# Unpadded operand planes with trimmed edge taps, a two-piece hand-off of the C plane to the matmuls, and the flag that selects the second weight pass

A Trainium2 kernel in raw Bass, reviewed for correctness before it was run.

## The reference

~~~python
import numpy as np
import jax
import jax.numpy as jnp
def _softmax(x, axis=-1):
    return jax.nn.softmax(x, axis=axis)
def _gelu(x):
    return jax.nn.gelu(x, approximate=True)
def _silu(x):
    return jax.nn.silu(x)
def _sigmoid(x):
    return jax.nn.sigmoid(x)
def _layernorm(x, axis=-1, eps=1e-05):
    m = jnp.mean(x, axis=axis, keepdims=True)
    v = jnp.var(x, axis=axis, keepdims=True)
    return (x - m) / jnp.sqrt(v + eps)
def _scatter_add(tgt, idx, src, axis=0):
    return tgt.at[idx].add(src)
def _segment_sum(src, seg, n):
    return jax.ops.segment_sum(src, seg, n)
kernel_name = 'mk_conv_preact_d1_conv_nchw256_r2_d849b3'
def setup_inputs(seed: int=0):
    np.random.seed(seed)
    _w = jnp.asarray
    def _rec_inputs():
        import jax
        import jax.numpy as jnp
        _gk = jax.random.key(seed)
        x = -0.0002091 + 1 * jax.random.normal(jax.random.fold_in(_gk, 1), (32, 128, 56, 56), jnp.float32)
        return x
    x = _rec_inputs()
    def _L0_conv_setup():
        import jax, jax.numpy as jnp
        import numpy as np
        THRESHOLD = 0.05
        def _quantize(weight, Wp, Wn):
            max_val = jnp.max(jnp.abs(weight))
            safe_max = jnp.where(max_val > 0, max_val, jnp.ones_like(max_val))
            w_norm = jnp.where(max_val > 0, weight / safe_max, weight)
            delta = THRESHOLD * jnp.max(jnp.abs(w_norm))
            tern = jnp.where(w_norm > delta, 1.0, jnp.where(w_norm < -delta, -1.0, 0.0)).astype(weight.dtype)
            wq = jnp.where(tern > 0, Wp[0] * tern, jnp.where(tern < 0, Wn[0] * tern, tern))
            return wq
        key = jax.random.key(seed)
        k1, k2, k3 = jax.random.split(key, 3)
        x = jax.random.normal(k1, (32, 128, 56, 56), dtype=jnp.float32)
        weight = jax.random.normal(k2, (128, 128, 3, 3), dtype=jnp.float32) * 0.05
        bias = jax.random.normal(k3, (128,), dtype=jnp.float32) * 0.01
        Wp = jnp.ones((1,), dtype=jnp.float32)
        Wn = jnp.ones((1,), dtype=jnp.float32)
        return {'x': x, 'weight': weight, 'bias': bias, 'Wp': Wp, 'Wn': Wn}
    _L0_conv_all = _L0_conv_setup()
    _L0_conv_in = {k: v for k, v in _L0_conv_all.items() if k in ('weight', 'bias', 'Wp', 'Wn')}
    del _L0_conv_all
    return {'x': x, 'L0_conv_weight': _L0_conv_in['weight'], 'L0_conv_bias': _L0_conv_in['bias'], 'L0_conv_Wp': _L0_conv_in['Wp'], 'L0_conv_Wn': _L0_conv_in['Wn']}
def reference(x, L0_conv_weight, L0_conv_bias, L0_conv_Wp, L0_conv_Wn):
    import jax
    import jax.numpy as jnp
    def _L0_conv_ref(x, weight, bias, Wp, Wn):
        import jax, jax.numpy as jnp
        import numpy as np
        THRESHOLD = 0.05
        def _quantize(weight, Wp, Wn):
            max_val = jnp.max(jnp.abs(weight))
            safe_max = jnp.where(max_val > 0, max_val, jnp.ones_like(max_val))
            w_norm = jnp.where(max_val > 0, weight / safe_max, weight)
            delta = THRESHOLD * jnp.max(jnp.abs(w_norm))
            tern = jnp.where(w_norm > delta, 1.0, jnp.where(w_norm < -delta, -1.0, 0.0)).astype(weight.dtype)
            wq = jnp.where(tern > 0, Wp[0] * tern, jnp.where(tern < 0, Wn[0] * tern, tern))
            return wq
        wq = _quantize(weight, Wp, Wn)
        out = jax.lax.conv_general_dilated(x, wq, window_strides=(1, 1), padding=((1, 1), (1, 1)), lhs_dilation=(1, 1), rhs_dilation=(1, 1), dimension_numbers=('NCHW', 'OIHW', 'NCHW'), feature_group_count=1)
        return out + bias[None, :, None, None]
    def _gn(v, G=32, eps=1e-05):
        B_, C_, H_, W_ = v.shape
        g = v.reshape(B_, G, C_ // G, H_, W_)
        m = jnp.mean(g, axis=(2, 3, 4), keepdims=True)
        s = jnp.var(g, axis=(2, 3, 4), keepdims=True)
        return ((g - m) / jnp.sqrt(s + eps)).reshape(v.shape)
    def _ln_c(v, eps=1e-06):
        m = jnp.mean(v, axis=1, keepdims=True)
        s = jnp.var(v, axis=1, keepdims=True)
        return (v - m) / jnp.sqrt(s + eps)
    def _ln_t(v, eps=1e-05):
        m = jnp.mean(v, axis=-1, keepdims=True)
        s = jnp.var(v, axis=-1, keepdims=True)
        return (v - m) / jnp.sqrt(s + eps)
    def _to_tokens(v):
        B_, C_, H_, W_ = v.shape
        return v.reshape(B_, C_, H_ * W_).transpose(0, 2, 1)
    def _from_tokens(t, like):
        B_, C_, H_, W_ = like.shape
        return t.transpose(0, 2, 1).reshape(B_, C_, H_, W_)
    x = x + _L0_conv_ref(_gn(x), L0_conv_weight, L0_conv_bias, L0_conv_Wp, L0_conv_Wn)
    return x
_drawn_inputs = setup_inputs
def setup_inputs(seed=0):
    import zlib
    import numpy as np
    out = dict(_drawn_inputs(seed))
    spreads = {}
    factors = {'L0_conv_bias': 174.019}
    for name, (base, spread) in spreads.items():
        noise = np.random.default_rng([zlib.crc32(name.encode()), seed]).standard_normal(out[name].shape)
        drawn = base * np.exp(spread * noise) if base else spread * noise
        out[name] = jnp.asarray(drawn.astype(out[name].dtype))
    for name, factor in factors.items():
        out[name] = (out[name] * factor).astype(out[name].dtype)
    return out
~~~

## The kernel before

This version passed the check below.

~~~python
from contextlib import ExitStack
import concourse.bass as bass
from concourse import mybir
P = 128
GROUPS = 32
EPS = 1e-5
THRESHOLD = 0.05
NORM_SCALE = 256.0
X_BUFS = 4
HALVES = 2
C, D, A, B = range(4)
EVEN, ODD = range(2)
HI, LO = range(2)
PSUM_BANK = 512
WARM_UP = 11
ALU = mybir.AluOpType
ACT = mybir.ActivationFunctionType
F16 = mybir.dt.float16
F32 = mybir.dt.float32
I32 = mybir.dt.int32
AX_X = mybir.AxisListType.X
def conv_preact_kernel(nc, x, weight, bias, wp, wn, out):
    N_IMG, CH, H, W = x.shape
    TAPS = 3
    PAIRS = H // 2
    ROWS = PAIRS // HALVES
    COLS = ROWS * W
    ROWS0 = PSUM_BANK // W
    PW = W + 2
    GROUP_N = CH // GROUPS * H * W
    assert CH == P and weight.shape == (P, P, TAPS, TAPS) and PAIRS % HALVES == 0
    assert N_IMG % X_BUFS == 0 and N_IMG >= 2 * X_BUFS
    assert ROWS0 < ROWS and (ROWS - ROWS0) * W < PSUM_BANK - 2
    x_dram = x.rearrange("n c h w -> n c (h w)")
    out_dram = out.rearrange("n c h w -> n c (h w)")
    with ExitStack() as ctx:
        def sb(name, shape, dt=F32):
            return ctx.enter_context(nc.sbuf_tensor(name, shape, dt))
        def sem(name):
            return ctx.enter_context(nc.semaphore(name))
        x_sb = [sb(f"x{b}", [P, H, W]) for b in range(X_BUFS)]
        plane = [[sb(f"plane{b}_{j}", [P, PAIRS, W]) for j in range(4)] for b in range(2)]
        parts = sb("parts", [P, 2, 4, 2, PAIRS, PW], F16)
        c_sb = sb("c_sb", [P, HALVES, ROWS, W])
        d_sb = sb("d_sb", [P, HALVES, ROWS, W])
        y_sb = [sb(f"y{b}", [P, H, W]) for b in range(2)]
        junk = sb("junk", [P, H * W], F16)
        w_raw = y_sb[1][:].rearrange("p h w -> p (h w)")[:, 0:P * TAPS * TAPS]
        w_pos = sb("w_pos", [P, P, TAPS, TAPS], F16)
        w_neg = sb("w_neg", [P, P, TAPS, TAPS], F16)
        w_sum = sb("w_sum", [P, TAPS, P], F16)
        w_mid = sb("w_mid", [P, TAPS, P], F16)
        w_comb = sb("w_comb", [P, 4, TAPS, P], F16)
        w_lhsT = sb("w_lhsT", [P, 4, TAPS, P], F16)
        ident = sb("ident", [P, P], F16)
        group_mean = sb("group_mean", [P, P])
        w_absmax = sb("w_absmax", [P, 1])
        w_max = sb("w_max", [P, 1])
        w_consts = sb("w_consts", [P, 8])
        bias_sb = sb("bias_sb", [P, 1])
        wp_sb = sb("wp_sb", [P, 1])
        wn_sb = sb("wn_sb", [P, 1])
        equal = sb("equal", [P, 1])
        differ = sb("differ", [1, 1], I32)
        no_bias = sb("no_bias", [P, 1])
        root_of_zero = sb("root_of_zero", [P, 1])
        out_scale = sb("out_scale", [P, 2, 2])
        sums = sb("sums", [P, X_BUFS, 2])
        negmean = sb("negmean", [P, X_BUFS])
        neg2mean = sb("neg2mean", [P, X_BUFS])
        mean = sb("mean", [P, X_BUFS])
        var_eps = sb("var_eps", [P, X_BUFS])
        std = sb("std", [P, X_BUFS])
        rstd0 = sb("rstd0", [P, X_BUFS])
        newton = sb("newton", [P, X_BUFS])
        norm_scale = sb("norm_scale", [P, X_BUFS])
        rows_ps = [[ctx.enter_context(nc.psum_tensor(f"{name}_rows{h}", [P, 2 * PSUM_BANK], F32))
                    for name in ("even", "odd")] for h in range(HALVES)]
        FIRST_COL = PSUM_BANK - ROWS0 * W
        var_ps = rows_ps[0][EVEN][:, 2 * PSUM_BANK - 2:2 * PSUM_BANK - 1]
        mean_ps = rows_ps[0][EVEN][:, 2 * PSUM_BANK - 1:2 * PSUM_BANK]
        first_mean_ps = rows_ps[1][ODD][:, 2 * PSUM_BANK - 1:2 * PSUM_BANK]
        def product_ps(h, odd, r0=0, r1=ROWS):
            return rows_ps[h][odd][:, FIRST_COL + r0 * W:FIRST_COL + r1 * W].rearrange("p (r w) -> p r w", w=W)
        x_loaded = [sem(f"x_loaded{b}") for b in range(X_BUFS)]
        prev_loaded = [sem(f"prev_loaded{b}") for b in range(X_BUFS)]
        residual_added = [[sem(f"residual_added{b}_{h}") for h in range(HALVES)] for b in range(2)]
        y_stored = [[sem(f"y_stored{b}_{h}") for h in range(HALVES)] for b in range(2)]
        w_loaded = sem("w_loaded")
        scalars_loaded = sem("scalars_loaded")
        consts_step = sem("consts_step")
        consts_ready = sem("consts_ready")
        w_max_local = sem("w_max_local")
        w_max_ready = sem("w_max_ready")
        w_step = sem("w_step")
        flag_ready = sem("flag_ready")
        scale_ready = sem("scale_ready")
        pads_zeroed = sem("pads_zeroed")
        w_comb_ready = sem("w_comb_ready")
        w_turned = sem("w_turned")
        w_ready = sem("w_ready")
        sum_ready = sem("sum_ready")
        first_mean_summed = sem("first_mean_summed")
        negmean_ready = sem("negmean_ready")
        sumsq_ready = sem("sumsq_ready")
        summed = sem("summed")
        var_ready = sem("var_ready")
        std_ready = sem("std_ready")
        rstd_ready = sem("rstd_ready")
        newton_ready = sem("newton_ready")
        scale_of_x_ready = sem("scale_of_x_ready")
        edges_ready = sem("edges_ready")
        plane_ready = [sem(f"plane_ready{j}") for j in range(4)]
        hi_ready = [sem(f"hi_ready{j}") for j in range(4)]
        lo_ready = [sem(f"lo_ready{j}") for j in range(4)]
        product_done = [sem(f"product_done{j}") for j in range(4)]
        c_ready = sem("c_ready")
        d_ready = sem("d_ready")
        even_done = sem("even_done")
        last_residual = sem("last_residual")
        odd_done = sem("odd_done")
        def wait(eng, s, value):
            if not (isinstance(value, int) and value <= 0):
                eng.wait_ge(s, value)
        class Image:
            def __init__(self, q, j):
                self.buf = j % X_BUFS
                self.turn = q + j // X_BUFS
                self.pair = j % 2
                self.q, self.j = q, j
            def count(self, per=1, plus=0):
                return self.q * (per * X_BUFS) + (self.j * per + plus)
            def pair_turns(self, per, plus=0):
                return self.q * (per * X_BUFS // 2) + (self.j // 2 * per + plus)
            def half(self, h, per=1, plus=0):
                return self.count(HALVES * per, h * per + plus)
        def slots(p, eng, emit):
            q0 = p * N_IMG // X_BUFS
            def edge_slot(k):
                emit(*[Image(q0, k + d) if 0 <= k + d < N_IMG else None for d in range(-1, 3)])
            for k in range(-1, 2):
                edge_slot(k)
            with eng.Fori(q0, q0 + N_IMG // X_BUFS - 1) as q:
                for j in range(2, X_BUFS + 2):
                    emit(*[Image(q, j + d) for d in range(-1, 3)])
            for k in range(N_IMG - X_BUFS + 2, N_IMG + 1):
                edge_slot(k)
        def turned_ps(j):
            return rows_ps[j // 2][j % 2][:, 0:TAPS * P]
        def b_slice(img):
            return slice(img.buf, img.buf + 1)
        def part(img, j, which):
            return parts[:, img.pair, j, which, :, 1:W + 1]
        block = ctx.enter_context(nc.Block())
        @block.sync
        def _(sp):
            sp.dma_start(w_raw, weight.rearrange("o i h w -> o (i h w)")).then_inc(w_loaded, 16)
            sp.dma_start(bias_sb[:], bias.rearrange("(c a) -> c a", a=1)).then_inc(scalars_loaded, 16)
            sp.dma_start(wp_sb[:], wp.rearrange("(a b) -> a b", a=1).broadcast_to([P, 1])).then_inc(scalars_loaded, 16)
            sp.dma_start(wn_sb[:], wn.rearrange("(a b) -> a b", a=1).broadcast_to([P, 1])).then_inc(scalars_loaded, 16)
            def run(p):
                def half_of(t, h):
                    return t[:, 2 * ROWS * h:2 * ROWS * (h + 1), :].rearrange("p h w -> p (h w)")
                def in_dram(t, img, h):
                    return t[img.count(plus=-p * N_IMG)][:, h * 2 * COLS:(h + 1) * 2 * COLS]
                def residuals(img, plus):
                    return img.pair_turns(16, plus - 16 * p * (img.pair == (N_IMG - 1) % 2))
                def load(img, h):
                    wait(sp, residual_added[img.pair][h], residuals(img, 16 - 16 * (X_BUFS // 2)))
                    sp.dma_start(half_of(x_sb[img.buf], h), in_dram(x_dram, img, h)).then_inc(x_loaded[img.buf], 16)
                def store(img, h, last):
                    if last:
                        sp.wait_ge(even_done, img.half(h, 1, 1))
                        sp.wait_ge(odd_done, img.half(h, 1, 1))
                    else:
                        sp.wait_ge(residual_added[img.pair][h], residuals(img, 16))
                    sp.dma_start(in_dram(out_dram, img, h), half_of(y_sb[img.pair], h)).then_inc(y_stored[img.pair][h], 16)
                def load_first_output(img):
                    for s in plane_ready + [edges_ready, sumsq_ready]:
                        sp.wait_ge(s, img.count(plus=1))
                    for h in range(HALVES):
                        sp.dma_start(half_of(x_sb[img.buf], h), in_dram(out_dram, img, h)).then_inc(prev_loaded[img.buf], 16)
                def emit(prev, now, nxt, far):
                    if nxt and not now:
                        load(nxt, 0)
                        load(nxt, 1)
                    if far:
                        load(far, 0)
                        load(far, 1)
                    if prev:
                        store(prev, 0, last=not now)
                        store(prev, 1, last=not now)
                    if p and nxt:
                        load_first_output(nxt)
                slots(p, sp, emit)
                for b in range(2):
                    for h in range(HALVES):
                        sp.wait_ge(y_stored[b][h], (p + 1) * N_IMG // 2 * 16)
            run(0)
            sp.wait_ge(flag_ready, 1)
            with sp.If(sp.value_load(differ[0:1, 0:1], min_val=0, max_val=1) != 0):
                run(1)
        @block.gpsimd
        def _(pool):
            nc.gpsimd.memset(group_mean[:], -1.0 / GROUP_N).then_inc(consts_step, 1)
            nc.gpsimd.memset(ident[:], 0.0).then_inc(consts_step, 1)
            pool.wait_ge(consts_step, 2)
            per = P // GROUPS
            g = group_mean[:].rearrange("p (g c) -> p g c", c=per)
            nc.gpsimd.affine_select(out=g, in_=g, compare_op=ALU.is_ge, fill=0.0, base=0,
                                    pattern=[[-per, GROUPS], [0, per]], channel_multiplier=1).then_inc(consts_step, 1)
            nc.gpsimd.affine_select(out=ident[:], in_=ident[:], compare_op=ALU.not_equal, fill=1.0, base=0,
                                    pattern=[[-1, P]], channel_multiplier=1).then_inc(consts_ready, 1)
            pool.wait_ge(consts_step, 3)
            nc.gpsimd.affine_select(out=g, in_=g, compare_op=ALU.is_ge, fill=0.0, base=per - 1,
                                    pattern=[[per, GROUPS], [0, per]], channel_multiplier=-1).then_inc(consts_ready, 1)
            pool.wait_ge(w_max_local, 1)
            nc.gpsimd.partition_all_reduce(w_max[:], w_absmax[:], P, bass.bass_isa.ReduceOp.max).then_inc(w_max_ready, 1)
            def run(p):
                def difference(img, j):
                    pool.wait_ge(x_loaded[img.buf], img.turn * 32 + 32)
                    wait(pool, lo_ready[j], img.count(plus=-1))
                    xs, u = x_sb[img.buf], plane[img.pair][j]
                    even, odd = xs[:, 0:H:2, :], xs[:, 1:H:2, :]
                    o, a, b = {D: (u[:], odd, even),
                               A: (u[:, 1:, :], odd[:, 0:PAIRS - 1, :], odd[:, 1:, :]),
                               B: (u[:, 0:PAIRS - 1, :], even[:, 0:PAIRS - 1, :], even[:, 1:, :])}[j]
                    nc.gpsimd.tensor_tensor(o, a, b, ALU.subtract).then_inc(plane_ready[j], 1)
                def add_residual(img, h):
                    written = img.half(h, 1, 1)
                    loaded = (img.turn - N_IMG // X_BUFS) * 32 + 32
                    if not isinstance(written, int):
                        written, loaded = pool.to_reg(written), pool.to_reg(loaded)
                    pool.wait_ge(consts_ready, 2)
                    pool.wait_ge(even_done, written)
                    pool.wait_ge(odd_done, written)
                    if p:
                        pool.wait_ge(prev_loaded[img.buf], loaded)
                    y, r = (t[:, 2 * ROWS * h:2 * ROWS * (h + 1), :].rearrange("p h w -> p (h w)")
                            for t in (y_sb[img.pair], x_sb[img.buf]))
                    pool.dma_start(y, r, accum_op=ALU.add).then_inc(residual_added[img.pair][h], 16)
                def add_last_residual(img, h):
                    if p:
                        pool.wait_ge(prev_loaded[img.buf], (img.turn - N_IMG // X_BUFS) * 32 + 32)
                    for odd, t, ready in ((1, c_sb, c_ready), (0, d_sb, d_ready)):
                        pool.wait_ge(ready, img.half(h, 1, 1))
                        first = 2 * ROWS * h + odd
                        nc.gpsimd.tensor_tensor(t[:, h], t[:, h], x_sb[img.buf][:, first:first + 2 * ROWS - 1:2, :],
                                                ALU.add).then_inc(last_residual, 1)
                def emit(prev, now, nxt, far):
                    if now and not nxt:
                        add_residual(prev, 1)
                        add_last_residual(now, 0)
                        add_last_residual(now, 1)
                    elif prev and now:
                        add_residual(prev, 1)
                    if nxt:
                        difference(nxt, D)
                        difference(nxt, A)
                        difference(nxt, B)
                    if now and nxt:
                        add_residual(now, 0)
                slots(p, pool, emit)
            run(0)
            pool.wait_ge(flag_ready, 1)
            with pool.If(pool.value_load(differ[0:1, 0:1], min_val=0, max_val=1) != 0):
                run(1)
        @block.scalar
        def _(act):
            act.wait_ge(pads_zeroed, 1)
            nc.scalar.activation(root_of_zero[:], no_bias[:], ACT.Sqrt)
            def run(p):
                def copy_c(img, h):
                    if p == 0:
                        act.wait_ge(scale_ready, 1)
                        act.wait_ge(scalars_loaded, 48)
                    act.wait_ge(product_done[C], img.half(h, 1, 1))
                    wait(act, odd_done, img.half(h, 1, -1))
                    nc.scalar.activation(c_sb[:, h], product_ps(h, EVEN), ACT.Identity,
                                         bias=(no_bias if p else bias_sb)[:, 0:1],
                                         scale=out_scale[:, p, 0:1]).then_inc(c_ready, 1)
                def make_hi(img, j):
                    act.wait_ge(scale_of_x_ready, img.count(plus=1))
                    act.wait_ge(plane_ready[j], img.count(plus=1))
                    if j in (A, B):
                        act.wait_ge(edges_ready, img.count(plus=1))
                    wait(act, product_done[j], img.count(HALVES, -HALVES))
                    nc.scalar.activation(part(img, j, HI), plane[img.pair][j][:], ACT.Copy,
                                         scale=norm_scale[:, b_slice(img)]).then_inc(hi_ready[j], 1)
                def sum_x(img):
                    act.wait_ge(x_loaded[img.buf], img.turn * 32 + 32)
                    wait(act, sumsq_ready, img.count())
                    nc.scalar.activation(junk[:], x_sb[img.buf][:].rearrange("p h w -> p (h w)"), ACT.Copy,
                                         accum_out=sums[:, (img.buf - 1) % X_BUFS, 1:2]).then_inc(sum_ready, 1)
                def take_mean(img, first):
                    if first:
                        act.wait_ge(first_mean_summed, 2 * p + img.j + 1)
                    else:
                        act.wait_ge(summed, img.count())
                        act.wait_ge(var_ready, img.count())
                    b, ps = b_slice(img), first_mean_ps if first else mean_ps
                    nc.scalar.activation(neg2mean[:, b], ps, ACT.Copy, scale=2.0)
                    nc.scalar.activation(mean[:, b], ps, ACT.Copy, scale=-1.0)
                    nc.scalar.activation(negmean[:, b], ps, ACT.Copy).then_inc(negmean_ready, 1)
                def edges(img):
                    act.wait_ge(negmean_ready, img.count(plus=1))
                    b = b_slice(img)
                    for j in (A, B):
                        wait(act, lo_ready[j], img.count(plus=-1))
                    xs, u = x_sb[img.buf], plane[img.pair]
                    nc.scalar.activation(u[A][:, 0, :], xs[:, 1, :], ACT.Identity, bias=mean[:, b], scale=-1.0)
                    nc.scalar.activation(u[B][:, PAIRS - 1, :], xs[:, H - 2, :], ACT.Identity,
                                         bias=negmean[:, b]).then_inc(edges_ready, 1)
                def sum_squares(img):
                    act.wait_ge(negmean_ready, img.count(plus=1))
                    act.wait_ge(sum_ready, img.count(plus=1))
                    nc.scalar.activation(junk[:], x_sb[img.buf][:].rearrange("p h w -> p (h w)"), ACT.Square,
                                         bias=negmean[:, b_slice(img)],
                                         accum_out=sums[:, img.buf, 0:1]).then_inc(sumsq_ready, 1)
                def root(img):
                    act.wait_ge(var_ready, img.count(plus=1))
                    nc.scalar.activation(std[:, b_slice(img)], var_eps[:, b_slice(img)], ACT.Sqrt).then_inc(std_ready, 1)
                def emit(prev, now, nxt, far):
                    first_slot, second_slot = not now and not prev, now and not prev
                    if now:
                        make_hi(now, A)
                    if first_slot:
                        sum_x(nxt)
                    if second_slot:
                        copy_c(now, 0)
                        make_hi(now, B)
                    if first_slot or second_slot:
                        take_mean(nxt, True)
                    if first_slot:
                        sum_squares(nxt)
                        edges(nxt)
                    elif nxt:
                        edges(nxt)
                        sum_squares(nxt)
                    if now and not second_slot:
                        copy_c(now, 0)
                        make_hi(now, B)
                    if now:
                        if far:
                            sum_x(far)
                        copy_c(now, 1)
                    if nxt:
                        root(nxt)
                    if now and far:
                        take_mean(far, False)
                    if nxt:
                        make_hi(nxt, C)
                        make_hi(nxt, D)
                    if first_slot:
                        sum_x(far)
                slots(p, act, emit)
            run(0)
            act.wait_ge(flag_ready, 1)
            with act.If(act.value_load(differ[0:1, 0:1], min_val=0, max_val=1) != 0):
                run(1)
        @block.vector
        def _(dve):
            nc.vector.memset(no_bias[:], 0.0).then_inc(pads_zeroed, 1)
            nc.vector.memset(parts[:].rearrange("p b j s r w -> p (b j s r) w")[:, :, 0:PW:PW - 1], 0.0).then_inc(pads_zeroed, 1)
            steps = [0]
            def step(ins):
                steps[0] += 1
                ins.then_inc(w_step, 1)
                dve.wait_ge(w_step, steps[0])
            dve.wait_ge(w_loaded, 16)
            pos = w_pos[:].rearrange("p c h w -> p (c h w)")
            neg = w_neg[:].rearrange("p c h w -> p (c h w)")
            nc.vector.tensor_reduce(w_absmax[:], w_raw, AX_X, ALU.max, apply_absolute_value=True).then_inc(w_max_local, 1)
            dve.wait_ge(scalars_loaded, 48)
            nc.vector.tensor_tensor(differ[:], wp_sb[0:1, :], wn_sb[0:1, :], ALU.is_equal).then_inc(flag_ready, 1)
            nc.vector.tensor_scalar(out_scale[:, 0, 0:1], wp_sb[:], 1.0 / NORM_SCALE, None, ALU.mult)
            nc.vector.tensor_scalar(out_scale[:, 0, 1:2], wp_sb[:], -1.0 / NORM_SCALE, None, ALU.mult)
            nc.vector.tensor_scalar(out_scale[:, 1, 0:1], wn_sb[:], -1.0 / NORM_SCALE, None, ALU.mult)
            nc.vector.tensor_scalar(out_scale[:, 1, 1:2], wn_sb[:], 1.0 / NORM_SCALE, None, ALU.mult).then_inc(scale_ready, 1)
            nc.vector.tensor_tensor(equal[:], wp_sb[:], wn_sb[:], ALU.not_equal)
            dve.wait_ge(w_max_ready, 1)
            col = [w_consts[:, i:i + 1] for i in range(6)]
            step(nc.vector.tensor_scalar(col[0], w_max[:], 0.0, None, ALU.is_equal))
            step(nc.vector.tensor_tensor(col[1], w_max[:], col[0], ALU.add))
            step(nc.vector.reciprocal(col[2], col[1]))
            nc.vector.tensor_scalar(w_raw, w_raw, col[2], None, ALU.mult)
            step(nc.vector.tensor_scalar(col[3], w_max[:], col[2], THRESHOLD, ALU.mult, ALU.mult))
            step(nc.vector.tensor_scalar(col[4], col[3], -1.0, None, ALU.mult))
            step(nc.vector.tensor_scalar(neg, w_raw, col[4], equal[:], ALU.is_lt, ALU.mult))
            step(nc.vector.scalar_tensor_tensor(pos, w_raw, col[3], neg, ALU.is_gt, ALU.subtract))
            nc.vector.tensor_scalar(neg, w_raw, col[4], None, ALU.is_lt)
            def combine(p):
                w = [(w_neg if p else w_pos)[:, :, kh, :].rearrange("p c k -> p k c") for kh in range(TAPS)]
                wait(dve, w_turned, 4 * p)
                step(nc.vector.tensor_tensor(w_sum[:], w[0], w[2], ALU.add))
                step(nc.vector.tensor_scalar(w_sum[:], w_sum[:], 0.5, None, ALU.mult))
                step(nc.vector.tensor_scalar(w_mid[:], w[1], 0.5, None, ALU.mult))
                nc.vector.tensor_tensor(w_comb[:, C], w_sum[:], w_mid[:], ALU.add)
                nc.vector.tensor_tensor(w_comb[:, D], w_mid[:], w_sum[:], ALU.subtract)
                nc.vector.tensor_scalar(w_comb[:, A], w[0], 1.0, None, ALU.mult)
                nc.vector.tensor_scalar(w_comb[:, B], w[2], -1.0, None, ALU.mult).then_inc(w_comb_ready, 1)
            def run(p):
                def turned_weights(js):
                    for j in js:
                        wait(dve, product_done[j], p * N_IMG * HALVES)
                        dve.wait_ge(w_turned, 4 * p + j + 1)
                        nc.vector.tensor_copy(w_lhsT[:, j].rearrange("p k c -> p (k c)"), turned_ps(j)).then_inc(w_ready, 1)
                def sum_plane(img):
                    dve.wait_ge(negmean_ready, img.count(plus=1))
                    wait(dve, lo_ready[C], img.count(plus=-1))
                    xs = x_sb[img.buf]
                    nc.vector.scalar_tensor_tensor(plane[img.pair][C][:], xs[:, 0:H:2, :], neg2mean[:, b_slice(img)],
                                                   xs[:, 1:H:2, :], ALU.add, ALU.add).then_inc(plane_ready[C], 1)
                def variance(img):
                    dve.wait_ge(summed, img.count(plus=1))
                    by = (NORM_SCALE / 2) ** -2
                    nc.vector.tensor_scalar(var_eps[:, b_slice(img)], var_ps, -by, EPS * by,
                                            ALU.mult, ALU.add).then_inc(var_ready, 1)
                def first_rstd(img):
                    b = b_slice(img)
                    dve.wait_ge(std_ready, img.count(plus=1))
                    nc.vector.reciprocal(rstd0[:, b], std[:, b]).then_inc(rstd_ready, 1)
                def newton_factor(img):
                    b = b_slice(img)
                    dve.wait_ge(rstd_ready, img.count(plus=1))
                    nc.vector.scalar_tensor_tensor(newton[:, b], rstd0[:, b], var_eps[:, b], rstd0[:, b],
                                                   ALU.mult, ALU.mult).then_inc(newton_ready, 1)
                def scale_of_x(img):
                    b = b_slice(img)
                    dve.wait_ge(newton_ready, img.count(plus=1))
                    nc.vector.scalar_tensor_tensor(norm_scale[:, b], newton[:, b], 3.0, rstd0[:, b], ALU.subtract,
                                                   ALU.mult, reverse0=True).then_inc(scale_of_x_ready, 1)
                def make_lo(img, j):
                    dve.wait_ge(hi_ready[j], img.count(plus=1))
                    nc.vector.scalar_tensor_tensor(part(img, j, LO), plane[img.pair][j][:], norm_scale[:, b_slice(img)],
                                                   part(img, j, HI), ALU.mult, ALU.subtract).then_inc(lo_ready[j], 1)
                def y_rows(img, h, odd):
                    first = 2 * ROWS * h + odd
                    return y_sb[img.pair][:, first:first + 2 * ROWS - 1:2, :]
                def copy_d(img, h):
                    dve.wait_ge(product_done[D], img.half(h, 1, 1))
                    wait(dve, even_done, img.half(h, 1, -1))
                    nc.vector.tensor_scalar(d_sb[:, h], product_ps(h, ODD), out_scale[:, p, 1:2],
                                            (no_bias if p else bias_sb)[:, 0:1], ALU.mult, ALU.add).then_inc(d_ready, 1)
                def output_rows(img, h, odd, last=False):
                    prod, other, ready, done = ((A, d_sb, d_ready, even_done), (B, c_sb, c_ready, odd_done))[odd]
                    dve.wait_ge(product_done[prod], img.half(h, 1, 1))
                    dve.wait_ge(ready, img.half(h, 1, 1))
                    if last:
                        dve.wait_ge(last_residual, 2 * HALVES * p + 2 * h + (1 if odd else 2))
                    wait(dve, y_stored[img.pair][h], img.pair_turns(16))
                    nc.vector.scalar_tensor_tensor(y_rows(img, h, odd), product_ps(h, odd), out_scale[:, p, 0:1],
                                                   other[:, h], ALU.mult, ALU.add).then_inc(done, 1)
                def emit(prev, now, nxt, far):
                    first_slot = not now and not prev
                    if prev:
                        output_rows(prev, 1, ODD, last=not now)
                    if now:
                        make_lo(now, A)
                        copy_d(now, 0)
                        make_lo(now, B)
                        output_rows(now, 0, EVEN, last=not nxt)
                    if nxt:
                        sum_plane(nxt)
                        if first_slot:
                            turned_weights((0, 1))
                        variance(nxt)
                        first_rstd(nxt)
                        newton_factor(nxt)
                        scale_of_x(nxt)
                        if first_slot:
                            turned_weights((2, 3))
                    if now:
                        copy_d(now, 1)
                        output_rows(now, 0, ODD, last=not nxt)
                    if nxt:
                        make_lo(nxt, C)
                        make_lo(nxt, D)
                    if now:
                        output_rows(now, 1, EVEN, last=not nxt)
                slots(p, dve, emit)
            combine(0)
            run(0)
            with dve.If(dve.value_load(differ[0:1, 0:1], min_val=0, max_val=1) != 0):
                combine(1)
                run(1)
        @block.tensor
        def _(pe):
            def run(p):
                def turn_weights():
                    pe.wait_ge(w_comb_ready, p + 1)
                    for s in (even_done, odd_done):
                        wait(pe, s, p * N_IMG * HALVES)
                    for j in range(4):
                        for kw in range(TAPS):
                            ins = nc.tensor.matmul(turned_ps(j)[:, kw * P:(kw + 1) * P], w_comb[:, j, kw, :], ident[:],
                                                   start=True, stop=True)
                        ins.then_inc(w_turned, 1)
                def warm_up():
                    for _ in range(WARM_UP):
                        nc.tensor.matmul(rows_ps[1][EVEN][:, PSUM_BANK:PSUM_BANK + TAPS * P], ident[:],
                                         w_comb[:, C].rearrange("p k c -> p (k c)"), start=True, stop=True)
                def sum_first_mean(img):
                    pe.wait_ge(sum_ready, img.count(plus=1))
                    wait(pe, negmean_ready, img.count())
                    nc.tensor.matmul(first_mean_ps, group_mean[:], sums[:, (img.buf - 1) % X_BUFS, 1:2],
                                     start=True, stop=True).then_inc(first_mean_summed, 1)
                def sum_groups(img, after):
                    pe.wait_ge(sumsq_ready, img.count(plus=1))
                    wait(pe, var_ready, img.count())
                    if after:
                        pe.wait_ge(sum_ready, after.count(plus=1))
                        pe.wait_ge(negmean_ready, after.count())
                    n = 2 if after else 1
                    nc.tensor.matmul(rows_ps[0][EVEN][:, 2 * PSUM_BANK - 2:2 * PSUM_BANK - 2 + n], group_mean[:],
                                     sums[:, img.buf, 0:n], start=True, stop=True).then_inc(summed, 1)
                def multiply(img, h, prod):
                    if h == 0:
                        pe.wait_ge(lo_ready[prod], img.count(plus=1))
                    if prod in (C, D):
                        wait(pe, {C: even_done, D: odd_done}[prod], img.half(h, 1, -1))
                    else:
                        pe.wait_ge({A: c_ready, B: d_ready}[prod], img.half(h, 1, 1))
                    odd = prod in (D, B)
                    for kw in range(TAPS):
                        for which in (HI, LO):
                            first, last = (kw, which) == (0, HI), (kw, which) == (TAPS - 1, LO)
                            for r0, r1 in ((0, ROWS0), (ROWS0, ROWS)):
                                ins = nc.tensor.matmul(product_ps(h, odd, r0, r1), w_lhsT[:, prod, kw, :],
                                                       parts[:, img.pair, prod, which, h * ROWS + r0:h * ROWS + r1, kw:kw + W],
                                                       start=first and prod in (C, D), stop=last,
                                                       skip_group_check=prod in (A, B))
                    ins.then_inc(product_done[prod], 1)
                def emit(prev, now, nxt, far):
                    first_slot, second_slot = not now and not prev, now and not prev
                    if first_slot:
                        wait(pe, odd_done, nxt.half(0))
                        wait(pe, even_done, nxt.half(0))
                        sum_first_mean(nxt)
                        turn_weights()
                        sum_groups(nxt, None)
                        warm_up()
                    if second_slot:
                        pe.wait_ge(w_ready, 4 * p + 4)
                        pe.wait_ge(pads_zeroed, 2)
                    if now:
                        pe.wait_ge(var_ready, now.count(plus=1))
                        if prev and nxt:
                            pe.wait_ge(negmean_ready, nxt.count(plus=1))
                        multiply(now, 0, C)
                        multiply(now, 0, D)
                        if second_slot:
                            sum_first_mean(nxt)
                        multiply(now, 1, C)
                        multiply(now, 0, A)
                        if second_slot:
                            pe.wait_ge(negmean_ready, nxt.count(plus=1))
                        multiply(now, 1, D)
                        if second_slot:
                            multiply(now, 0, B)
                        if nxt:
                            pe.wait_ge(even_done, now.half(0, 1, 1))
                            sum_groups(nxt, far)
                        if not second_slot:
                            multiply(now, 0, B)
                        multiply(now, 1, A)
                        multiply(now, 1, B)
                slots(p, pe, emit)
            pe.wait_ge(consts_ready, 2)
            run(0)
            pe.wait_ge(flag_ready, 1)
            with pe.If(pe.value_load(differ[0:1, 0:1], min_val=0, max_val=1) != 0):
                run(1)
_INS = ['x', 'L0_conv_weight', 'L0_conv_bias', 'L0_conv_Wp', 'L0_conv_Wn']
def kernel(**inputs):
    import numpy as _np
    import concourse.bacc as _bacc
    from concourse import mybir as _mybir
    from concourse.bass_utils import run_bass_kernel_spmd as _run
    nc = _bacc.Bacc("TRN2", target_bir_lowering=False, num_devices=1)
    arrays, args = {}, []
    for name in _INS:
        a = _np.ascontiguousarray(inputs[name])
        arrays[f"in_{name}_dram"] = a
        args.append(nc.dram_tensor(f"in_{name}_dram", a.shape, _mybir.dt.from_np(a.dtype), kind="ExternalInput").ap())
    shape = inputs['x'].shape
    args.append(nc.dram_tensor("out_0_dram", shape, _mybir.dt.float32, kind="ExternalOutput").ap())
    conv_preact_kernel(nc, *args)
    r = _run(nc, [arrays], core_ids=[0])
    return r.results[0]["out_0_dram"]
~~~

## The change

The change drops the two zero columns around each fp16 operand row. The left and right taps instead run on 55 columns, inside an accumulation that the full-width centre tap opens and closes, so the pad memset and its wait go away. The C plane is split and handed over in two pieces, so that the first half's matmuls can begin after 14 row pairs rather than 28. The comparison of Wp and Wn is set so that equal scales use one ternary pass and only unequal scales take the second pass.

~~~diff
--- before.py
+++ after.py
@@ -9,8 +9,9 @@
 X_BUFS = 4
 HALVES = 2
 C, D, A, B = range(4)
 EVEN, ODD = range(2)
+CUTS = (2, 1, 1, 1)
 HI, LO = range(2)
 PSUM_BANK = 512
 WARM_UP = 11
 ALU = mybir.AluOpType
@@ -25,9 +26,8 @@
     PAIRS = H // 2
     ROWS = PAIRS // HALVES
     COLS = ROWS * W
     ROWS0 = PSUM_BANK // W
-    PW = W + 2
     GROUP_N = CH // GROUPS * H * W
     assert CH == P and weight.shape == (P, P, TAPS, TAPS) and PAIRS % HALVES == 0
     assert N_IMG % X_BUFS == 0 and N_IMG >= 2 * X_BUFS
     assert ROWS0 < ROWS and (ROWS - ROWS0) * W < PSUM_BANK - 2
@@ -39,9 +39,9 @@
         def sem(name):
             return ctx.enter_context(nc.semaphore(name))
         x_sb = [sb(f"x{b}", [P, H, W]) for b in range(X_BUFS)]
         plane = [[sb(f"plane{b}_{j}", [P, PAIRS, W]) for j in range(4)] for b in range(2)]
-        parts = sb("parts", [P, 2, 4, 2, PAIRS, PW], F16)
+        parts = sb("parts", [P, 2, 4, 2, PAIRS, W], F16)
         c_sb = sb("c_sb", [P, HALVES, ROWS, W])
         d_sb = sb("d_sb", [P, HALVES, ROWS, W])
         y_sb = [sb(f"y{b}", [P, H, W]) for b in range(2)]
         junk = sb("junk", [P, H * W], F16)
@@ -94,9 +94,9 @@
         w_max_ready = sem("w_max_ready")
         w_step = sem("w_step")
         flag_ready = sem("flag_ready")
         scale_ready = sem("scale_ready")
-        pads_zeroed = sem("pads_zeroed")
+        zero_ready = sem("zero_ready")
         w_comb_ready = sem("w_comb_ready")
         w_turned = sem("w_turned")
         w_ready = sem("w_ready")
         sum_ready = sem("sum_ready")
@@ -148,10 +148,15 @@
         def turned_ps(j):
             return rows_ps[j // 2][j % 2][:, 0:TAPS * P]
         def b_slice(img):
             return slice(img.buf, img.buf + 1)
+        def piece(t, j, i):
+            n = PAIRS // CUTS[j]
+            return t[:, i * n:(i + 1) * n, :]
         def part(img, j, which):
-            return parts[:, img.pair, j, which, :, 1:W + 1]
+            return parts[:, img.pair, j, which]
+        def used(img, j):
+            return img.count(CUTS[j], -CUTS[j])
         block = ctx.enter_context(nc.Block())
         @block.sync
         def _(sp):
             sp.dma_start(w_raw, weight.rearrange("o i h w -> o (i h w)")).then_inc(w_loaded, 16)
@@ -218,9 +223,9 @@
             nc.gpsimd.partition_all_reduce(w_max[:], w_absmax[:], P, bass.bass_isa.ReduceOp.max).then_inc(w_max_ready, 1)
             def run(p):
                 def difference(img, j):
                     pool.wait_ge(x_loaded[img.buf], img.turn * 32 + 32)
-                    wait(pool, lo_ready[j], img.count(plus=-1))
+                    wait(pool, lo_ready[j], used(img, j))
                     xs, u = x_sb[img.buf], plane[img.pair][j]
                     even, odd = xs[:, 0:H:2, :], xs[:, 1:H:2, :]
                     o, a, b = {D: (u[:], odd, even),
                                A: (u[:, 1:, :], odd[:, 0:PAIRS - 1, :], odd[:, 1:, :]),
@@ -266,9 +271,9 @@
             with pool.If(pool.value_load(differ[0:1, 0:1], min_val=0, max_val=1) != 0):
                 run(1)
         @block.scalar
         def _(act):
-            act.wait_ge(pads_zeroed, 1)
+            act.wait_ge(zero_ready, 1)
             nc.scalar.activation(root_of_zero[:], no_bias[:], ACT.Sqrt)
             def run(p):
                 def copy_c(img, h):
                     if p == 0:
@@ -284,10 +289,11 @@
                     act.wait_ge(plane_ready[j], img.count(plus=1))
                     if j in (A, B):
                         act.wait_ge(edges_ready, img.count(plus=1))
                     wait(act, product_done[j], img.count(HALVES, -HALVES))
-                    nc.scalar.activation(part(img, j, HI), plane[img.pair][j][:], ACT.Copy,
-                                         scale=norm_scale[:, b_slice(img)]).then_inc(hi_ready[j], 1)
+                    for i in range(CUTS[j]):
+                        nc.scalar.activation(piece(part(img, j, HI), j, i), piece(plane[img.pair][j], j, i), ACT.Copy,
+                                             scale=norm_scale[:, b_slice(img)]).then_inc(hi_ready[j], 1)
                 def sum_x(img):
                     act.wait_ge(x_loaded[img.buf], img.turn * 32 + 32)
                     wait(act, sumsq_ready, img.count())
                     nc.scalar.activation(junk[:], x_sb[img.buf][:].rearrange("p h w -> p (h w)"), ACT.Copy,
@@ -305,9 +311,9 @@
                 def edges(img):
                     act.wait_ge(negmean_ready, img.count(plus=1))
                     b = b_slice(img)
                     for j in (A, B):
-                        wait(act, lo_ready[j], img.count(plus=-1))
+                        wait(act, lo_ready[j], used(img, j))
                     xs, u = x_sb[img.buf], plane[img.pair]
                     nc.scalar.activation(u[A][:, 0, :], xs[:, 1, :], ACT.Identity, bias=mean[:, b], scale=-1.0)
                     nc.scalar.activation(u[B][:, PAIRS - 1, :], xs[:, H - 2, :], ACT.Identity,
                                          bias=negmean[:, b]).then_inc(edges_ready, 1)
@@ -359,10 +365,9 @@
             with act.If(act.value_load(differ[0:1, 0:1], min_val=0, max_val=1) != 0):
                 run(1)
         @block.vector
         def _(dve):
-            nc.vector.memset(no_bias[:], 0.0).then_inc(pads_zeroed, 1)
-            nc.vector.memset(parts[:].rearrange("p b j s r w -> p (b j s r) w")[:, :, 0:PW:PW - 1], 0.0).then_inc(pads_zeroed, 1)
+            nc.vector.memset(no_bias[:], 0.0).then_inc(zero_ready, 1)
             steps = [0]
             def step(ins):
                 steps[0] += 1
                 ins.then_inc(w_step, 1)
@@ -371,14 +376,14 @@
             pos = w_pos[:].rearrange("p c h w -> p (c h w)")
             neg = w_neg[:].rearrange("p c h w -> p (c h w)")
             nc.vector.tensor_reduce(w_absmax[:], w_raw, AX_X, ALU.max, apply_absolute_value=True).then_inc(w_max_local, 1)
             dve.wait_ge(scalars_loaded, 48)
-            nc.vector.tensor_tensor(differ[:], wp_sb[0:1, :], wn_sb[0:1, :], ALU.is_equal).then_inc(flag_ready, 1)
+            nc.vector.tensor_tensor(differ[:], wp_sb[0:1, :], wn_sb[0:1, :], ALU.not_equal).then_inc(flag_ready, 1)
             nc.vector.tensor_scalar(out_scale[:, 0, 0:1], wp_sb[:], 1.0 / NORM_SCALE, None, ALU.mult)
             nc.vector.tensor_scalar(out_scale[:, 0, 1:2], wp_sb[:], -1.0 / NORM_SCALE, None, ALU.mult)
             nc.vector.tensor_scalar(out_scale[:, 1, 0:1], wn_sb[:], -1.0 / NORM_SCALE, None, ALU.mult)
             nc.vector.tensor_scalar(out_scale[:, 1, 1:2], wn_sb[:], 1.0 / NORM_SCALE, None, ALU.mult).then_inc(scale_ready, 1)
-            nc.vector.tensor_tensor(equal[:], wp_sb[:], wn_sb[:], ALU.not_equal)
+            nc.vector.tensor_tensor(equal[:], wp_sb[:], wn_sb[:], ALU.is_equal)
             dve.wait_ge(w_max_ready, 1)
             col = [w_consts[:, i:i + 1] for i in range(6)]
             step(nc.vector.tensor_scalar(col[0], w_max[:], 0.0, None, ALU.is_equal))
             step(nc.vector.tensor_tensor(col[1], w_max[:], col[0], ALU.add))
@@ -406,9 +411,9 @@
                         dve.wait_ge(w_turned, 4 * p + j + 1)
                         nc.vector.tensor_copy(w_lhsT[:, j].rearrange("p k c -> p (k c)"), turned_ps(j)).then_inc(w_ready, 1)
                 def sum_plane(img):
                     dve.wait_ge(negmean_ready, img.count(plus=1))
-                    wait(dve, lo_ready[C], img.count(plus=-1))
+                    wait(dve, lo_ready[C], used(img, C))
                     xs = x_sb[img.buf]
                     nc.vector.scalar_tensor_tensor(plane[img.pair][C][:], xs[:, 0:H:2, :], neg2mean[:, b_slice(img)],
                                                    xs[:, 1:H:2, :], ALU.add, ALU.add).then_inc(plane_ready[C], 1)
                 def variance(img):
@@ -430,11 +435,13 @@
                     dve.wait_ge(newton_ready, img.count(plus=1))
                     nc.vector.scalar_tensor_tensor(norm_scale[:, b], newton[:, b], 3.0, rstd0[:, b], ALU.subtract,
                                                    ALU.mult, reverse0=True).then_inc(scale_of_x_ready, 1)
                 def make_lo(img, j):
-                    dve.wait_ge(hi_ready[j], img.count(plus=1))
-                    nc.vector.scalar_tensor_tensor(part(img, j, LO), plane[img.pair][j][:], norm_scale[:, b_slice(img)],
-                                                   part(img, j, HI), ALU.mult, ALU.subtract).then_inc(lo_ready[j], 1)
+                    for i in range(CUTS[j]):
+                        dve.wait_ge(hi_ready[j], img.count(CUTS[j], i + 1))
+                        nc.vector.scalar_tensor_tensor(piece(part(img, j, LO), j, i), piece(plane[img.pair][j], j, i),
+                                                       norm_scale[:, b_slice(img)], piece(part(img, j, HI), j, i),
+                                                       ALU.mult, ALU.subtract).then_inc(lo_ready[j], 1)
                 def y_rows(img, h, odd):
                     first = 2 * ROWS * h + odd
                     return y_sb[img.pair][:, first:first + 2 * ROWS - 1:2, :]
                 def copy_d(img, h):
@@ -514,22 +521,23 @@
                     n = 2 if after else 1
                     nc.tensor.matmul(rows_ps[0][EVEN][:, 2 * PSUM_BANK - 2:2 * PSUM_BANK - 2 + n], group_mean[:],
                                      sums[:, img.buf, 0:n], start=True, stop=True).then_inc(summed, 1)
                 def multiply(img, h, prod):
-                    if h == 0:
-                        pe.wait_ge(lo_ready[prod], img.count(plus=1))
+                    if h < CUTS[prod]:
+                        pe.wait_ge(lo_ready[prod], img.count(CUTS[prod], h + 1))
                     if prod in (C, D):
                         wait(pe, {C: even_done, D: odd_done}[prod], img.half(h, 1, -1))
                     else:
                         pe.wait_ge({A: c_ready, B: d_ready}[prod], img.half(h, 1, 1))
                     odd = prod in (D, B)
-                    for kw in range(TAPS):
-                        for which in (HI, LO):
-                            first, last = (kw, which) == (0, HI), (kw, which) == (TAPS - 1, LO)
-                            for r0, r1 in ((0, ROWS0), (ROWS0, ROWS)):
-                                ins = nc.tensor.matmul(product_ps(h, odd, r0, r1), w_lhsT[:, prod, kw, :],
-                                                       parts[:, img.pair, prod, which, h * ROWS + r0:h * ROWS + r1, kw:kw + W],
-                                                       start=first and prod in (C, D), stop=last,
+                    for kw, which in ((1, HI), (0, HI), (0, LO), (2, HI), (2, LO), (1, LO)):
+                        to, of = max(1 - kw, 0), max(kw - 1, 0)
+                        n = W - abs(kw - 1)
+                        for r0, r1 in ((0, ROWS0), (ROWS0, ROWS)):
+                                ins = nc.tensor.matmul(product_ps(h, odd, r0, r1)[:, :, to:to + n], w_lhsT[:, prod, kw, :],
+                                                       parts[:, img.pair, prod, which, h * ROWS + r0:h * ROWS + r1, of:of + n],
+                                                       start=(kw, which) == (1, HI) and prod in (C, D),
+                                                       stop=(kw, which) == (1, LO),
                                                        skip_group_check=prod in (A, B))
                     ins.then_inc(product_done[prod], 1)
                 def emit(prev, now, nxt, far):
                     first_slot, second_slot = not now and not prev, now and not prev
@@ -541,9 +549,8 @@
                         sum_groups(nxt, None)
                         warm_up()
                     if second_slot:
                         pe.wait_ge(w_ready, 4 * p + 4)
-                        pe.wait_ge(pads_zeroed, 2)
                     if now:
                         pe.wait_ge(var_ready, now.count(plus=1))
                         if prev and nxt:
                             pe.wait_ge(negmean_ready, nxt.count(plus=1))
~~~

## The check

The check is the build for the chip, then a run in the instruction-level simulator with its race detector on. The run must end, and the outputs must be finite and agree with the reference within bounds. The ways it can end:

A. it passes
B. a data race: two accesses to the same memory (SBUF, PSUM or DRAM) that nothing orders, a PSUM bank conflict among them
C. a semaphore race: a wait that different increments can meet, or an increment or clear that is not ordered with a wait and can change what the wait sees
D. deadlock or hang: instructions wait on each other for ever, whether the build finds the cycle, the simulator stops, or the run times out
E. NaN or inf turns up in an output or on the way
F. wrong values: finite, but they differ from the reference by more than the check allows
G. a read of memory that was never written or still holds another tile's data, or an access out of bounds
H. the build refuses the kernel: no space, an operand or instruction that the hardware rules do not allow, or a check of the builder such as low-precision accumulation
I. the chip stops the program with an error

## The review, before the run

**Column arithmetic.**
- For kw=0, `to=1, of=0, n=55`, so output w reads input w-1.
- For kw=2, `to=0, of=1, n=55`, so output w reads w+1.
- For kw=1 the full 56 columns are used.
- The missing terms are zeros of the normalised input, which is what the pads held. Output and moving shapes agree, at [9,55] and [5,55] for the side taps.

**PSUM accumulation (least trusted place).**
- `FIRST_COL` is 8, so rows 0–8 fill columns 8–511 of the first bank and rows 9–13 fill columns 512–791 of the second.
- (1, HI) comes first and starts both banks at full width, so every later column finds its bit set. The trimmed taps then add, and (1, LO) closes at full width.
- A `start` clears the written-bits of a whole bank. Each bank gets one per C or D product, before any trimmed tap.
- A and B add onto bits left by C and D. Between C and A, or D and B, no other `start` touches the same bank. `sum_groups` waits for `even_done` of half 0. `sum_first_mean(nxt)` precedes `multiply(now, 1, D)`.
- The residual doubt is whether the group check, active for C and D, accepts a 55-column member of a group opened on 56 columns. The member lies inside the opened region and bank, so it should.

**Counts with `CUTS = (2, 1, 1, 1)`.** For image i:
- ACT raises `hi_ready[C]` to 2i+1 and then 2i+2. `make_lo` waits for `count(2, i + 1)`, the same two values.
- PE half h waits for `lo_ready[C]` ≥ 2i+h+1. Piece h is rows 14h to 14h+13, exactly the rows `h * ROWS + r0:h * ROWS + r1` that it reads.
- For D, A and B, only h=0 waits, and `emit` always issues h=0 before h=1.
- `used(img, C)` is 2i-2, meaning both pieces of image i-2 are finished. For the others it is i-1, as before.
- Every reader of `lo_ready` was converted: `difference`, `edges`, `sum_plane` and `multiply`.

**Reuse of buffers.**
- `make_hi` waits for `product_done[j]` ≥ 2(i-1) before both pieces, so PE has finished image i-2 in that `parts` pair.
- LO writes follow through `hi_ready`.
- `plane[C]` is rewritten only after both LO pieces, and each LO piece waited for its HI piece.
- x buffers: the split pieces read `plane`, not `x_sb`, and `sum_plane` still reads x in one instruction. `residual_added` therefore still implies that the x reads are over.

**PSUM reads by other engines.** The `var_ready` and `negmean_ready` waits ahead of `multiply(now, 0, C)` are kept. An earlier start on C therefore cannot collide with reads of `var_ps` or `mean_ps`. `w_ready` still protects the turned weights.

**Removed semaphore.** `zero_ready` is raised once and ACT waits for 1. No use of `PW` or `pads_zeroed` remains. All 56 columns of `parts` are written, and rows 0 of A and 27 of B come from `edges`.

**Flag.**
- The inputs have Wp = Wn = 1. The old comparison gave `differ`=1 and `equal`=0, so both passes ran.
- Now `differ`=0 and `equal`=1. `pos` becomes (w > t) − (w < −t), the ternary weight, and one pass scaled by Wp/256 is the whole convolution.
- `combine` is linear, and its values are multiples of 0.5, exact in fp16. Bias and residual x belong to pass 0.
- Skipping `run(1)` leaves nothing waiting: each engine waits for `flag_ready` (DVE set it itself), and SP waits for all `y_stored` counts at the end of `run(0)`.

**Space, alignment, numerics.** `parts` shrinks by 1792 bytes per partition. A start at column 1 is 2 bytes in, legal for fp16. HI/LO precision is unchanged, and only the order of the sums differs.

**Deadlock.** The new PE waits are met by DVE pieces that depend on ACT pieces. Of the products, those depend only on ones of earlier images, and the other waits of `make_hi`, `scale_of_x_ready`, `plane_ready` and `edges_ready`, are unchanged, so there is no new cycle.

Chances: A 0.90, B 0.02, C 0.01, D 0.01, E 0.01, F 0.02, G 0.01, H 0.02, I 0.00.

Forecast: A

## The result

The version passed the check.

## Why

**The flag and the weights changed together.** `setup_inputs` gives Wp = Wn = 1. The earlier version's `ALU.is_equal` into `differ` sent it through both passes, and `ALU.not_equal` into `equal` gave zero, so `w_pos` held only the positive entries. Both comparisons are now reversed. `differ` is 0, `equal` is 1, and `pos` becomes (w > t) − (w < −t). One pass scaled by the two columns of `out_scale[:, 0]`, plus and minus Wp/256, is then the whole convolution.

Flipping only `differ` would have skipped `run(1)` while `w_pos` still lacked its negatives. Flipping only `equal` would have subtracted them twice. Either way the values are finite and wrong.

**Semaphore counts follow the two pieces.** For image i, ACT raises `hi_ready[C]` to 2i+1 and 2i+2, and DVE waits for `img.count(CUTS[j], i + 1)`, the same values. PE waits for `img.count(CUTS[prod], h + 1)`. Piece h holds rows 14h to 14h+13, which half h's matmuls read.

A wait left at i+1 would be too weak for the second piece of image 0, and for both pieces from image 1 on. At image 1 the two increments from image 0 already meet the value 2, so DVE could read an unfinished HI piece. A reuse wait left at i−1 has the same defect: at image 8 it asks for 7, but 14 shows that image 6 is finished. `used(img, j)` gives 2i−2 for C.

**Reuse of `parts` and `x_sb`.** `wait(act, product_done[j], img.count(HALVES, -HALVES))` stands before both HI pieces, so image i−2 has been multiplied in both halves. PE may read piece 0 while piece 1 is being written, but those are different rows. `sum_plane` is still one instruction over all of x. Even the first C half therefore depends on every x read that `sum_plane` makes.

**Trimmed taps.** For kw=0, output columns 1–55 read inputs 0–54. For kw=2, outputs 0–54 read inputs 1–55. Swapping `to` and `of` would shift the side taps by two columns in all.

Dropping the pads is sound because full-width HI and LO writes fill `parts`, and `edges` supplies row 0 of A and row 27 of B. The matmuls never index beyond column 55.

**PSUM accumulation.** Each C or D product starts each of its two banks with a full-width (1, HI) matmul: columns 8–511 in one bank and 512–791 in the next. The Trainium skill, "PSUM — Partial Sum Buffer", says a strided output sets bits only on the columns it addresses, and that a start clears the whole bank. Here the start covers every product column before a 55-column tap adds. `sum_groups` also starts in the second even bank of half 0, but in the slots that multiply an image it stands after `pe.wait_ge(even_done, now.half(0, 1, 1))`, and in a pass's first slot it comes before any product of that pass.

**What stays open.** With these inputs `combine(1)` and `run(1)` are skipped, so the new layout and counts in the second pass are not run. By the code, `count` continues from 32 images there. No run left one part of the change out, so the pass does not show whether the tap order had to be this one. No timing is shown.

## On a chip

Nothing shown ran on a chip, so the speed gained by the split and the cost of the 55-column PSUM patterns remain open; the Trainium skill, "PSUM — Partial Sum Buffer", says that a non-contiguous pattern slows matmuls significantly. The same page says the chip raises no error when one group's start clears another's bits. A mistake in the order of starts argued from the code would therefore show there as wrong values, to be caught by a comparison with a reference.

## The review in hindsight

The forecast was right. Its deciding steps were the conversion of every `lo_ready` reader to `CUTS` and the match between piece rows and half rows. It also worked out both flags together, rather than treating the change of `differ` as a mere shortcut.

It named the trimmed members of an open accumulation group as the place of least trust and left a residual doubt: "so it should". The pass settles that the build and simulator accept them.

There is a real gap. Under "Flag" it showed that skipping `run(1)` leaves nothing waiting, but did not add that the check therefore no longer exercises the second pass. The earlier version's two-pass run covered the old layout and old counts only. This did not alter the forecast, but it limits what the pass proves.

## What to carry to other kernels

When one hand-off is split into several, recompute every wait on its semaphore, reuse waits included: a value left over from one increment per trip is met too early. When padding is replaced by trimmed operands, check that a full-width start covers every output column, and that no other start falls in that bank before the last matmul that adds onto those columns. When a flag selects a path, change the data prepared for that path with it, and note which path the check's inputs no longer reach.
